# A change to a kernel

A Trainium2 kernel in raw Bass. Each change is traced through the code before it is run; then its result is given, and at the end why.

## The inputs

From the reference program:

~~~python
kernel_name = 'mk_flamingo_gated_d2_seqx_r4_f7f04f'
~~~

The reference program's inputs, by name, type and shape:

~~~text
x: float32 [1, 2048, 256]
ctx_1024: float32 [1, 1601, 256]
mask_BxS2_bf1: bool [1, 1601]
g_xattn: float32 [2]
g_ffn: float32 [2]
L0_xattn_gm: float32 [256]
L0_xattn_bm: float32 [256]
L0_xattn_gl: float32 [256]
L0_xattn_bl: float32 [256]
L0_xattn_Wq: float32 [256, 1024]
L0_xattn_Wk: float32 [256, 1024]
L0_xattn_Wv: float32 [256, 1024]
L0_xattn_Wo: float32 [1024, 256]
L0_ffn_W1: float32 [1024, 256]
L0_ffn_b1: float32 [1024]
L0_ffn_W2: float32 [256, 1024]
L0_ffn_b2: float32 [256]
L0_ffn_scale: float32 []
L1_xattn_Wq: float32 [256, 256]
L1_xattn_bq: float32 [256]
L1_xattn_Wk: float32 [256, 256]
L1_xattn_bk: float32 [256]
L1_xattn_Wv: float32 [256, 256]
L1_xattn_bv: float32 [256]
L1_xattn_Wo: float32 [256, 256]
L1_xattn_bo: float32 [256]
L1_ffn_wqkv: float32 [2, 256, 1536]
L1_ffn_q_scale: float32 [2, 64]
L1_ffn_k_scale: float32 [2, 64]
L1_ffn_wo: float32 [2, 512, 256]
L1_ffn_ln_g: float32 [2, 256]
L1_ffn_ln_b: float32 [2, 256]
L1_ffn_w1: float32 [2, 256, 1364]
L1_ffn_b1: float32 [2, 1364]
L1_ffn_w2: float32 [2, 682, 256]
L1_ffn_b2: float32 [2, 256]
~~~

## The kernel

This version passes the check below. Parts that the changes do not touch are left out, as marked.

~~~python
import numpy as np
import concourse.bass as bass
from concourse import mybir
from contextlib import ExitStack
fp32 = mybir.dt.float32
fp16 = mybir.dt.float16
bf16 = mybir.dt.bfloat16
int32 = mybir.dt.int32
ALU = mybir.AluOpType
ACT = mybir.ActivationFunctionType
AX = mybir.AxisListType
P = 128
S, D = 2048, 256
CTX = 1601
ST = S // P
CT = -(-CTX // P)
CLAST = CTX - (CT - 1) * P
DK = D // P
EPS = 1e-5
BANK = 512
AH, AD = 16, 64
PAIRS = AH // 2
KT = CT + ST
KEYS = KT * P
# ... lines 25 to 28 left out
LEAD = 2
ds = bass.ds
FF_SCALE = 32.0
# ... lines 32 to 34 left out
    return engine.scalar_tensor_tensor(out=lo, in0=x, scalar=FF_SCALE, in1=hi, op0=ALU.mult, op1=ALU.subtract)
def take_hi(engine, hi, x):
    return engine.tensor_copy(hi, x)
def take_lo(engine, lo, x, hi):
    return engine.tensor_tensor(lo, x, hi, ALU.subtract)
# ... lines 40 to 51 left out
class Memory:
    def __init__(self, nc, ctx):
        self.nc, self.ctx, self.sems, self.free = nc, ctx, {}, []
        self.X = self.sbuf("X", [P, ST, D])
        self.ident = self.sbuf("ident", [P, P])
# ... lines 57 to 62 stand in the diff
    def sem(self, name):
        self.sems[name] = self.free.pop() if self.free else self.ctx.enter_context(self.nc.semaphore(name))
        return self.sems[name]
    def give_back(self, prefix, sp):
        ended = [self.sems.pop(name) for name in list(self.sems) if name.startswith(prefix)]
        for sem in ended:
            sp.sem_clear(sem)
        self.free += ended
def token_statistics(nc, m, name, src, T, twice=False, sems=None, loads=None):
    sems = sems or name
    with ExitStack() as own:
        sb = lambda n, s, d=fp32: own.enter_context(nc.sbuf_tensor(f"{name}_{n}", s, d))
        stats = sb("stats", [P, T, 6])
        work = sb("work", [P, 8, T])
        mean, rstd = m.mean[:, 0:T], m.rstd[:, 0:T]
        stats_done, step = m.sem(f"{sems}_stats"), m.sem(f"{sems}_step")
        root_wanted, root_done = m.sem(f"{sems}_rootw"), m.sem(f"{sems}_root")
        with nc.Block() as block:
# ... lines 81 to 85 left out
            def _(dve):
# ... lines 87 to 89 left out
                me, mo = stats[:, :, 1], stats[:, :, 4]
                qe, qo = stats[:, :, 2], stats[:, :, 5]
                done = [0]
                def chain(ins):
                    done[0] += 1
                    ins.then_inc(step, 1)
                    dve.wait_ge(step, done[0])
# ... lines 97 to 130 left out
        normed, transposed, moved = m.sem(f"{sems}_normed"), m.sem(f"{sems}_tr"), m.sem(f"{sems}_mv")
# ... lines 132 to 164 left out
def score_maxima_dve(nc, m, dve, spans, partial, negated, at, row, scored, reduced, base_s, base_r):
    with dve.Fori(0, ST) as t:
        for s, (c0, n) in enumerate(spans):
# ... lines 168 to 173 left out
            nc.vector.tensor_reduce(out, m.PS[:, -(-n // BANK) - 1, 0:w], AX.X, ALU.max).then_inc(reduced, 1)
    dve.wait_ge(reduced, base_r + ST * len(spans))
    nc.vector.tensor_reduce(negated[:], partial[:].rearrange("p s a t -> p t (s a)"), AX.X, ALU.max,
                            negate=True).then_inc(reduced, 1)
    dve.wait_ge(scored, base_s + (ST * len(spans) + 1))
# ... lines 179 to 185 stand in the diff
        aff = sb("aff", [P, 4, DK])
        valid, valid_w = sb("valid", [P, KT]), sb("valid_w", [P, KT])
        aux_k, aux_q = sb("aux_k", [P, KEYS], fp16), sb("aux_q", [P, S], fp16)
        gate_raw = sb("gate_raw", [P, 4])
        mask_in, valid_in = sb("mask", [P, CTX], mybir.dt.uint8), sb("valid_in", [P, CT], mybir.dt.uint8)
        K_hi, K_lo = ([sb(f"K_{part}{e}", [P, KEYS], fp16) for e in range(2)] for part in ("hi", "lo"))
        Q_hi, Q_lo = ([sb(f"Q_{part}{e}", [P, S], fp16) for e in range(2)] for part in ("hi", "lo"))
# ... lines 193 to 197 left out
        w_hi, w_lo = ([sb(f"w{n}_{part}", [P, DK, P], fp16) for n in "qkv"] for part in ("hi", "lo"))
        W_SCALE = 64.0
# ... lines 200 to 205 left out
        inverse, half = sb("inverse", [P, BANK]), sb("half", [P, BANK])
        squares = [[sb(f"squares{j}{i}", [P, BANK], bf16) for i in range(4)] for j in range(2)]
        head_ones = sb("head_ones", [P, 32], bf16)
        peaks, top, bound = sb("peaks", [P, 3]), sb("top", [1, 3]), sb("bound", [1, 1])
# ... lines 210 to 215 stand in the diff
        ctx_tile = lambda t: probs[t // 4][:, t % 4 * D:(t % 4 + 1) * D]
        staged = prob_sums
        NKU, NQU, NVU = -(-KEYS // BANK), S // BANK, -(-KT // 4)
        UNITS, NORMS = NKU + NQU + NVU, NKU + NQU
        CHUNKS = S // BANK
        STEPS = CHUNKS * KT
        MIXES = ST // 2
        SCALE = AD ** -0.5
# ... lines 224 to 259 left out
        mixed, added = (m.sem(f"a_{n}") for n in ("mixed", "added"))
# ... lines 261 to 265 left out
        ident_in, gate_in, small_in, masks_in, aux_in = (m.sem(f"a_{n}") for n in ("ident_in", "gate_in", "small_in", "masks_in", "aux_in"))
        ctx_in, x_in = [m.sem(f"a_ctx_in{i}") for i in range(4)], [m.sem(f"a_x_in{i}") for i in range(2)]
        tail_cleared, ones_done, gate_done, aux_done = (m.sem(f"a_{n}") for n in ("tail_cleared", "ones_done", "gate_done", "aux_done"))
        stats_done, ln_step, root_wanted, root_done = (m.sem(f"a_{n}") for n in ("stats", "ln_step", "root_wanted", "root_done"))
        ln_staged, ln_turned, ln_moved, ln_split = (m.sem(f"a_{n}") for n in ("ln_staged", "ln_turned", "ln_moved", "ln_split"))
        GROUPS = [(0, range(4 * g, min(4 * g + 4, CT)), 4 * g * P) for g in range(-(-CT // 4))]
        CTX_GROUPS = len(GROUPS)
        GROUPS += [(1, range(4 * g, 4 * g + 4), LAT0 + 4 * g * P) for g in range(ST // 4)]
        LN_BANK = 4
# ... lines 275 to 283 left out
        def pairs(engine, pair):
            for i in range(PAIRS):
                pair(i, i % 2, i == 0, i == PAIRS - 1)
        with nc.Block() as block:
            @block.sync
            def _(sp):
# ... lines 290 to 298 left out
                sp.dma_start(m.ident[:], ident_d).then_inc(ident_in, 16)
                for g in range(CTX_GROUPS - 1):
                    sp.dma_start(probs[g][:].rearrange("p (t d) -> p t d", d=D),
                                 ctx_d[4 * g * P:4 * (g + 1) * P, :].rearrange("(t p) d -> p t d", p=P)).then_inc(ctx_in[g], 16)
                sp.wait_ge(tail_cleared, 1)
                sp.dma_start(ctx_tile(CT - 1)[0:CLAST, :], ctx_d[(CT - 1) * P:CTX, :]).then_inc(ctx_in[3], 16)
                for i in range(2):
                    sp.dma_start(m.X[:, 8 * i:8 * i + 8, :],
                                 x_d[8 * i * P:8 * (i + 1) * P, :].rearrange("(t p) d -> p t d", p=P)).then_inc(x_in[i], 16)
                sp.dma_start(aff[:], affines_d).then_inc(small_in, 16)
                sp.dma_start(valid_in[:], valid_d).then_inc(small_in, 16)
                load_w(0)
                sp.dma_start(gate_raw[:], gates_d.partition_broadcast(P)).then_inc(gate_in, 16)
                sp.dma_start(mask_in[32:33, :], mask_d).then_inc(masks_in, 16)
# ... lines 313 to 322 stand in the diff
                nc.gpsimd.memset(ones[:], 1.0)
                nc.gpsimd.memset(head_ones[:], 0.0).then_inc(ones_done, 1)
                pool.wait_ge(ones_done, 1)
                for h in range(2):
                    nc.gpsimd.memset(head_ones[64 * h:64 * h + 64, h:h + 1], 1.0).then_inc(ones_done, 1)
                def split_wo(i):
                    pool.wait_ge(wo_loaded, (i + 1) * 16)
                    if i:
                        pool.wait_ge(mixed, i * MIXES)
                    nc.gpsimd.tensor_scalar(wo[:], wo[:], W_SCALE, None, ALU.mult).then_inc(wo_scaled, 1)
                    pool.wait_ge(wo_scaled, i + 1)
                    take_hi(nc.gpsimd, wo_hi[:], wo[:]).then_inc(wo_hi_done, 1)
                    pool.wait_ge(wo_hi_done, i + 1)
                    take_lo(nc.gpsimd, wo_lo[:], wo[:], wo_hi[:]).then_inc(wo_split, 1)
                def split_heads(i, c):
                    n, cols = i * CHUNKS + c, slice(c * BANK, (c + 1) * BANK)
# ... lines 339 to 511 left out
                def turn_group(G):
                    pe.wait_ge(ln_staged, G + 1)
                    if G >= 2:
                        pe.wait_ge(ln_moved, G - 1)
                    for k in range(DK):
                        for j in range(len(GROUPS[G][1])):
                            last = nc.tensor.transpose(m.PS[:, LN_BANK + 2 * (G % 2) + k, j * P:(j + 1) * P],
                                                       staged[G % 2][:, j * D + k * P:j * D + (k + 1) * P], m.ident[:])
                    last.then_inc(ln_turned, 1)
# ... lines 521 to 568 left out
            def _(act):
# ... lines 570 to 650 left out
                move_group(7)
# ... lines 652 to 654 left out
                nc.scalar.preload_act_table(ACT.Exp)
                pairs(act, pair)
                for j in range(2):
# ... lines 658 to 663 stand in the diff
                def chain(ins):
                    steps[0] += 1
                    ins.then_inc(ln_step, 1)
                    dve.wait_ge(ln_step, steps[0])
                def statistics(kind, tiles):
                    for t in tiles:
                        x = m.X[:, t, :] if kind else ctx_tile(t)
                        nc.vector.bn_stats(stats[kind][:, t, :], x).then_inc(stats_done, 1)
                def variance(kind):
                    dve.wait_ge(stats_done, CT + (ST if kind else 0))
                    w, st = work[kind], stats[kind]
                    me, mo, qe, qo = st[:, :, 1], st[:, :, 4], st[:, :, 2], st[:, :, 5]
# ... lines 676 to 685 left out
                def invert_root(kind, n):
                    dve.wait_ge(root_done, n)
                    chain(nc.vector.reciprocal(means[kind][1][:], work[kind][:, 7, :]))
                def second_norm():
                    w, rstd = work[1], m.rstd[:]
# ... lines 691 to 695 left out
                def invert_second():
                    w, rstd = work[1], m.rstd[:]
# ... lines 698 to 700 left out
                def stage(G):
                    if G >= 2:
                        dve.wait_ge(ln_turned, G - 1)
                    kind, tiles, _ = GROUPS[G]
                    mean, rstd = means[kind]
                    for j, t in enumerate(tiles):
                        x = m.X[:, t, :] if kind else ctx_tile(t)
                        last = nc.vector.tensor_scalar(staged[G % 2][:, j * D:(j + 1) * D], x, mean[:, t:t + 1], rstd[:, t:t + 1],
                                                       ALU.subtract, ALU.mult)
                    last.then_inc(ln_staged, 1)
# ... lines 711 to 921 left out
                bound_of(0)
                take_first([17, 18, 19])
# ... lines 924 to 1006 stand in the diff
                                                    blocks2[:, r].rearrange("p i a -> p (i a)"), start=True, stop=True)
                        last.then_inc(outer, 1)
                def raise_tiles(c, tiles):
                    pe.wait_ge(y_split, c + 1)
                    for t in tiles:
                        pe.wait_ge(w_split, t + 1)
                        if c * HT + t >= 4:
                            pe.wait_ge(acted, c * HT + (t - 3))
                        for k in range(DK):
                            cols, tokens = slice(t * P, (t + 1) * P), slice(c * BANK, (c + 1) * BANK)
                            last = split_matmul(nc, m.PS[:, t % 4, :], (W1_hi[:, k, cols], W1_lo[:, k, cols]),
                                                (yT_hi[:, k, tokens], yT_lo[:, k, tokens]), k == 0, k == DK - 1)
                        last.then_inc(up, 1)
                def lower(c):
                    pe.wait_ge(w_split, HT + 1)
                    for u in range(2):
                        pe.wait_ge(hidden_split, (c + 1) * HT)
                        if c:
                            pe.wait_ge(biased, c * 2)
                        for t in range(2):
                            tokens = slice((2 * u + t) * P, (2 * u + t + 1) * P)
                            for h in range(HT):
                                last = split_matmul(nc, m.PS[:, DOWN + u, t * D:(t + 1) * D],
# ... lines 1030 to 1073 stand in the diff
                def chain(ins):
                    steps[0] += 1
# ... lines 1076 to 1097 stand in the diff
                    for j in range(4):
                        t = g * 4 + j
                        last = nc.vector.tensor_scalar(staged[g % 2][:, j, :], m.X[:, t, :], m.mean[:, t:t + 1],
# ... lines 1101 to 1118 stand in the diff
                                                       op0=ALU.mult, op1=ALU.add).then_inc(updated, 1)
                def split_tokens(c):
                    tokens = slice(c * BANK, (c + 1) * BANK)
                    dve.wait_ge(moved, c + 1)
                    take_hi(nc.vector, yT_hi[:, :, tokens], yT[c % 2][:]).then_inc(y_hi, 1)
                    dve.wait_ge(y_hi, c + 1)
                    take_lo(nc.vector, yT_lo[:, :, tokens], yT[c % 2][:], yT_hi[:, :, tokens]).then_inc(y_split, 1)
                def split_tiles(c, tiles):
                    for t in tiles:
                        n = c * HT + t
                        dve.wait_ge(acted, n + 1)
                        if t == 0 and c >= 2:
                            dve.wait_ge(down, (c - 1) * 2)
                        take_hi(nc.vector, hidden_hi[c % 2][:, t, :], hidden[t % 4][:]).then_inc(hid_hi, 1)
                        dve.wait_ge(hid_hi, n + 1)
                        take_lo(nc.vector, hidden_lo[c % 2][:, t, :], hidden[t % 4][:],
                                hidden_hi[c % 2][:, t, :]).then_inc(hidden_split, 1)
                def output(c):
                    for u in range(2):
                        dve.wait_ge(down, c * 2 + (u + 1))
                        if c:
                            dve.wait_ge(added, c * 2)
                        nc.vector.scalar_tensor_tensor(out=out_b[u][:], in0=m.PS[:, DOWN + u, :], scalar=1 / FF_SCALE,
                                                       in1=b2[:].rearrange("p t d -> p (t d)"), op0=ALU.mult,
                                                       op1=ALU.add).then_inc(biased, 1)
                    for u in range(2):
                        dve.wait_ge(biased, c * 2 + (u + 1))
# ... lines 1146 to 1179 stand in the diff
CH_HEADS, CH_D = 16, 16
GROUP = 4
LH, LD = 8, 64
INNER = LH * LD
class ProjectionWeights:
    SIGNALS = ("w_in", "qkv_scaled", "qkv_hi", "qkv_split")
    PIECES = [(k, slice(c * BANK, (c + 1) * BANK)) for c in range(3) for k in range(DK)]
    def __init__(self, nc, m, sources):
        self.nc, self.sources = nc, sources
        self.hi, self.lo = m.sbuf("qkv_hi", [P, DK, 3 * INNER], fp16), m.sbuf("qkv_lo", [P, DK, 3 * INNER], fp16)
        self.s = {n: m.sem(f"d_{n}") for n in self.SIGNALS}
    def load(self, sp, raw, l):
        sp.dma_start(raw[:], self.sources[l]).then_inc(self.s["w_in"], 16)
# ... lines 1193 to 1195 left out
        for k, cols in self.PIECES:
            x = raw[:, k, cols]
            nc.gpsimd.tensor_scalar(x, x, FF_SCALE, None, ALU.mult).then_inc(s["qkv_scaled"], 1)
        for i, (k, cols) in enumerate(self.PIECES):
            pool.wait_ge(s["qkv_scaled"], l * n + i + 1)
            take_hi(nc.gpsimd, self.hi[:, k, cols], raw[:, k, cols]).then_inc(s["qkv_hi"], 1)
        for i, (k, cols) in enumerate(self.PIECES):
            pool.wait_ge(s["qkv_hi"], l * n + i + 1)
            take_lo(nc.gpsimd, self.lo[:, k, cols], raw[:, k, cols], self.hi[:, k, cols]).then_inc(s["qkv_split"], 1)
def add_projected(nc, m, name, src, w, bias, gate):
    with ExitStack() as own:
        sb = lambda n, s, d=fp32: own.enter_context(nc.sbuf_tensor(f"{name}_{n}", s, d))
        srcT = sb("srcT", [P, DK, S])
        biased_sum = [sb(f"sum{i}", [P, BANK]) for i in range(2)]
        turned, moved, mixed, biased, added = (m.sem(f"{name}_{n}") for n in
# ... lines 1211 to 1248 left out
    def __init__(self, nc, m, own, sources):
        sb = lambda n, s: own.enter_context(nc.sbuf_tensor(f"c_{n}", s, fp32))
        self.sources = sources
        self.cT, self.w = sb("cT", [P, DK * CTX]), sb("wqkv", [P, 3, DK, D])
        self.bqk, self.bv = sb("bqk", [P, 2, 2]), sb("bv", [P, D])
        self.loaded = m.sem("c_loaded")
        self.LOADED = 6 * 16
    def load(self, sp):
        ctxT_d, wq_d, wk_d, wv_d, bqk_d, bv_d = self.sources
# ... lines 1258 to 1262 left out
def narrow_attention(nc, m, ci, rows_d, wo_d, bo_d, q_parts, k_parts, pw):
    SCALE = CH_D ** -0.5
    with ExitStack() as own:
        sb = lambda n, s, d=fp32: own.enter_context(nc.sbuf_tensor(f"c_{n}", s, d))
# ... lines 1267 to 1269 left out
        with ExitStack() as inner:
# ... lines 1271 to 1289 left out
            with ExitStack() as proj:
                sp_ = lambda n, s, d=fp32: proj.enter_context(nc.sbuf_tensor(f"c_{n}", s, d))
# ... lines 1292 to 1307 left out
                    m.sem(f"c_{n}") for n in ("stats", "ln_step", "root_wanted", "root_done"))
# ... lines 1309 to 1358 left out
                        def turn_group(g):
                            pe.wait_ge(staged_done, g + 1)
                            if g >= 2:
                                pe.wait_ge(x_moved, g - 1)
                            for k in range(DK):
                                for j in range(4):
                                    last = nc.tensor.transpose(m.PS[:, TURN_BANK + 2 * (g % 2) + k, j * P:(j + 1) * P],
                                                               staged[g % 2][:, j, k * P:(k + 1) * P], m.ident[:])
                            last.then_inc(x_turned, 1)
# ... lines 1368 to 1424 left out
                        def move_group(g):
                            act.wait_ge(x_turned, g + 1)
                            for k in range(DK):
                                last = nc.scalar.activation(xT[:, k, g * BANK:(g + 1) * BANK],
                                                            m.PS[:, TURN_BANK + 2 * (g % 2) + k, :], ACT.Copy)
                            last.then_inc(x_moved, 1)
# ... lines 1431 to 1447 left out
                        def chain(ins):
                            steps[0] += 1
                            ins.then_inc(ln_step, 1)
                            dve.wait_ge(ln_step, steps[0])
# ... lines 1452 to 1474 left out
                        def stage(g):
                            if g >= 2:
                                dve.wait_ge(x_turned, g - 1)
                            for j in range(4):
                                t = g * 4 + j
                                last = nc.vector.tensor_scalar(staged[g % 2][:, j, :], m.X[:, t, :], m.mean[:, t:t + 1],
                                                               m.rstd[:, t:t + 1], ALU.subtract, ALU.mult)
                            last.then_inc(staged_done, 1)
# ... lines 1483 to 1692 left out
GT = -(-HID // P)
# ... lines 1694 to 1706 left out
    def __init__(self, sb):
        self.tables, self.scales = sb("tables", [P, 2, ST, 2, LD]), sb("scales", [P, 2, 2, LD])
        self.masks, self.wo = sb("masks", [P, 2, 2 * P]), sb("wo", [P, 4, D])
        self.w1_hi, self.w1_lo = sb("w1_hi", [P, DK, 2, GT, P], fp16), sb("w1_lo", [P, DK, 2, GT, P], fp16)
        self.w2_hi, self.w2_lo = sb("w2_hi", [P, GT, D], fp16), sb("w2_lo", [P, GT, D], fp16)
        self.raw = [sb(f"raw{i}", [P, BANK]) for i in range(RAW)]
        self.b1, self.b2, self.aff = sb("b1", [P, 2, GT]), sb("b2", [P, 2, D]), sb("aff", [P, 2, DK])
# ... lines 1714 to 1721 left out
    for part in range(W1_PARTS + W2_PARTS):
# ... lines 1723 to 1731 left out
def windowed_attention(nc, m, name, Z, tn, pw, wm, w, l, s):
    base = l * ST
    with ExitStack() as own:
        sb = lambda n, sh, d=fp32: own.enter_context(nc.sbuf_tensor(f"{name}_{n}", sh, d))
# ... lines 1736 to 1759 left out
        with nc.Block() as block:
# ... lines 1761 to 2133 left out
            def _(pool):
# ... lines 2135 to 2163 left out
                def root(w):
# ... lines 2165 to 2168 left out
                    squared, first, product, step, inverse_root, limited = (norms[:, i, :] for i in range(6))
# ... lines 2170 to 2201 left out
FFN_SIGNALS = LN_PARTS + ("up", "acted", "gated", "hid_hi", "hidden_split", "down", "biased", "f_added", "ffn_in", "raw0_in",
                          "raw1_in", "raw2_in", "w_hi", "w_split", "b1_scaled")
CH = S // BANK
DOWN_BANK = 4
class ShiftedNorm:
# ... lines 2207 to 2213 stand in the diff
        self.hT_hi, self.hT_lo = ([sb(f"hT_{part}{i}", [P, DK, BANK], fp16) for i in range(2)] for part in ("hi", "lo"))
        self.steps = 0
    def after(self, engine, sem, count):
        if count > 0:
            engine.wait_ge(self.s[sem], count)
    def copy_first_half(self, pool, l, c):
        self.after(pool, "added", l * ST + 4 * c + 4)
        self.after(pool, "h_turned", l * CH + c - 1)
        self.nc.gpsimd.tensor_copy(self.shifted[c % 2][:, :, 0:P], self.Z[:, 4 * c:4 * c + 4, 0:P]).then_inc(self.s["first_half"], 1)
    def shift_half(self, pe, l, c):
        nc, bank = self.nc, self.m.PS[:, self.SHIFT_BANKS[c], :]
# ... lines 2225 to 2230 left out
        first = 1 if c == 0 else 0
# ... lines 2232 to 2260 left out
    def chain(self, dve, ins):
        self.steps += 1
        ins.then_inc(self.s["step"], 1)
        dve.wait_ge(self.s["step"], self.steps)
    def statistics(self, dve, l, c):
        nc, stats, work = self.nc, self.stats, self.work
# ... lines 2267 to 2271 left out
        me, mo, qe, qo = stats[:, :, 1], stats[:, :, 4], stats[:, :, 2], stats[:, :, 5]
# ... lines 2273 to 2279 left out
        self.chain(dve, nc.vector.scalar_tensor_tensor(out=work[:, 5, :], in0=work[:, 2, :], scalar=1.0 / D,
                                                       in1=work[:, 3, :], op0=ALU.mult, op1=ALU.add))
        nc.vector.tensor_tensor(work[:, 6, :], work[:, 4, :], work[:, 5, :], ALU.add).then_inc(self.s["root_wanted"], 1)
    def stage(self, dve, l, c):
        nc = self.nc
        dve.wait_ge(self.s["root_done"], l * CH + c + 1)
        self.chain(dve, nc.vector.reciprocal(self.rstd[:], self.work[:, 7, :]))
        for j in range(4):
            x = self.shifted[c % 2][:, j, :]
            last = nc.vector.tensor_scalar(x, x, self.mean[:, j:j + 1], self.rstd[:, j:j + 1], ALU.subtract, ALU.mult)
        last.then_inc(self.s["staged"], 1)
# ... lines 2291 to 2300 left out
        sb = lambda n, sh, d=fp32: own.enter_context(nc.sbuf_tensor(f"{name}_{n}", sh, d))
        w1_hi, w1_lo, w2_hi, w2_lo = wm.w1_hi, wm.w1_lo, wm.w2_hi, wm.w2_lo
        b1, b2, aff = wm.b1, wm.b2, wm.aff
# ... lines 2304 to 2306 left out
        gelus = [sb(f"gelu{i}", [P, BANK]) for i in range(2)]
# ... lines 2308 to 2473 left out
        sb = lambda n, sh, d=fp32: own.enter_context(nc.sbuf_tensor(f"d_{n}", sh, d))
# ... lines 2475 to 2497 left out
LAYER_INPUTS = ("wqkv", "scales", "wo", "w1", "b1", "w2", "b2", "aff")
def flamingo_blocks(nc, d):
    q_parts = [nc.dram_tensor(f"q_part{i}", (P, DK, S), fp16, kind="Internal").ap() for i in range(2)]
    k_parts = [nc.dram_tensor(f"k_part{i}", (P, DK, CTX), fp16, kind="Internal").ap() for i in range(2)]
# ... lines 2502 to 2513 stand in the diff
    f = np.float32
    half = np.arange(0, LD, 2, dtype=f)
    inv_freq = (f(1.0) / f(10000.0) ** (half / f(LD))).astype(f)
    pos = np.arange(S, dtype=f)
    angle = np.tile((pos[:, None] * inv_freq[None, :]).astype(f), 2)
    base = ((half + f(0.4 * LD)) / f(1.4 * LD)).astype(f)
    power = ((pos - S // 2) / f(P // 2)).astype(f)
    scale = np.tile((base[None, :] ** power[:, None]).astype(f), 2)
# ... lines 2522 to 2524 left out
def window_masks():
    i, j = np.arange(P)[:, None], np.arange(P)[None, :]
    big = np.float32(-1e30)
    mask = np.zeros((P, 2, 2 * P), np.float32)
# ... lines 2529 to 2532 left out
def lay_out(a):
    rows = lambda w, n: w.reshape(n, P, -1).transpose(1, 0, 2)
    col = lambda v: v.reshape(-1, P).T
    twice = lambda v: np.stack([v, v])
    d = dict(x=a["x"][0], ident=np.eye(P, dtype=np.float32), gates=np.concatenate([a["g_xattn"], a["g_ffn"]]),
             ctx=a["ctx_1024"][0], mask=a["mask_BxS2_bf1"].view(np.uint8), ctxT=rows(a["ctx_1024"][0].T, DK),
             rotary=rotary_tables(), masks=window_masks())
    aux_k, aux_q = np.zeros((P, KEYS), np.float16), np.zeros((P, S), np.float16)
# ... lines 2541 to 2560 left out
        w1, b1 = np.zeros((D, 2, GT * P), np.float32), np.zeros((2, GT * P), np.float32)
# ... lines 2562 to 2581 left out
~~~

## The check

Each version is built for the chip and then run in the instruction-level simulator with its race detector on. The run must end, and the outputs must be finite and agree with the reference within bounds. A version can fail by a data race, a semaphore race, a deadlock, NaN or inf, wrong values, a read of memory that it has not written, or a refusal by the build. The simulator fills memory that was never written with NaN and refuses most reads of bytes that still belong to an earlier tile.

## Change 1, to the kernel above

~~~diff
--- before.py
+++ after.py
@@ -57,6 +57,7 @@
         self.gate = self.sbuf("gate", [P, 4])
         self.mean = self.sbuf("mean", [P, ST])
         self.rstd = self.sbuf("rstd", [P, ST])
+        self.spare = self.sbuf("spare", [P, 2, 1024])
         self.PS = ctx.enter_context(nc.psum_tensor("PS", [P, 8, BANK], fp32))
     def sbuf(self, name, shape, dtype=fp32):
         return self.ctx.enter_context(self.nc.sbuf_tensor(name, shape, dtype))
@@ -179,7 +180,35 @@
     for a, r in zip(at, row):
         last = nc.vector.tensor_copy(r, m.PS[a:a + 1, 0:4, :].rearrange("p b c -> p (b c)"))
     last.then_inc(reduced, 1)
-def context_attention(nc, m, x_d, ident_d, gates_d, ctx_d, mask_d, valid_d, aux_k_d, aux_q_d, affines_d, wq_d, wk_d, wv_d, wo_d):
+class LoraStart:
+    PAIRED, GROUPS = 8, 3
+    def __init__(self, nc, m, w1_d, scale_d, ident_d):
+        self.nc, self.w1_d, self.scale_d, self.ident_d = nc, w1_d, scale_d, ident_d
+        rows = self.GROUPS * self.PAIRED
+        self.W1T = m.spare[:]
+        self.pairs = m.sbuf("lora_pairs", [rows, 2, D], fp16)
+        self.mask, self.scale = m.sbuf("lora_mask", [rows, 8]), m.sbuf("lora_scale", [P, 1])
+        self.w1_in, self.small_in, self.pairs_in, self.scaled = (
+            m.sem(f"b_{n}") for n in ("w1_in", "small_in", "pairs_in", "scaled"))
+        self.scale_ready, self.first_done, self.first_hi, self.first_split = (
+            m.sem(f"b_{n}") for n in ("scale_ready", "first", "first_hi", "first_split"))
+        self.SMALL_IN, self.PAIRS_IN = (self.GROUPS + 1) * 16, 2 * self.GROUPS * 16
+    def load_small(self, sp):
+        n = self.PAIRED
+        sp.dma_start(self.scale[:], self.scale_d.partition_broadcast(P)).then_inc(self.small_in, 16)
+        for g in range(self.GROUPS):
+            sp.dma_start(self.mask[g * n:(g + 1) * n, :], self.ident_d[0:n, 0:8]).then_inc(self.small_in, 16)
+    def load_weight(self, sp):
+        sp.dma_start(self.W1T, self.w1_d).then_inc(self.w1_in, 16)
+    def lay_pairs(self, sp, parts):
+        n = self.PAIRED
+        sp.wait_ge(self.first_split, 1)
+        for g, chosen in enumerate(((0, 1), (1, 0), (0, 0))):
+            for o, part in enumerate(chosen):
+                sp.dma_start(self.pairs[g * n:(g + 1) * n, o, :],
+                             parts[1 + o:1 + o + 2 * n:2, part, :]).then_inc(self.pairs_in, 16)
+        sp.wait_ge(self.pairs_in, self.PAIRS_IN)
+def context_attention(nc, m, lora, x_d, ident_d, gates_d, ctx_d, mask_d, valid_d, aux_k_d, aux_q_d, affines_d, wq_d, wk_d, wv_d, wo_d):
     with ExitStack() as own:
         sb = lambda n, s, d=fp32: own.enter_context(nc.sbuf_tensor(f"a_{n}", s, d))
         kv_hi, kv_lo = sb("kv_hi", [P, DK, KEYS], fp16), sb("kv_lo", [P, DK, KEYS], fp16)
@@ -210,6 +239,8 @@
         passed = sb("passed", [1, 2])
         spans = [(0, 4 * BANK), (4 * BANK, KEYS - 4 * BANK)]
         partial, negated = sb("partial", [P, len(spans), 2, ST]), sb("negated", [P, ST])
+        first, first_parts = sb("first", [P, D]), sb("first_parts", [P, 2, D], fp16)
+        head_stats, head_work = sb("head_stats", [P, 4, 6]), sb("head_work", [P, 8, 4])
         stats = [sb(f"stats{i}", [P, n, 6]) for i, n in enumerate((CT, ST))]
         work = [sb(f"work{i}", [P, 8, n]) for i, n in enumerate((CT, ST))]
         means = [(sb("ctx_mean", [P, CT]), sb("ctx_rstd", [P, CT])), (m.mean, m.rstd)]
@@ -313,10 +344,13 @@
                 sp.dma_start(mask_in[96:97, :], mask_d).then_inc(masks_in, 16)
                 sp.dma_start(aux_k[:], aux_k_d).then_inc(aux_in, 16)
                 sp.dma_start(aux_q[:], aux_q_d).then_inc(aux_in, 16)
+                lora.load_small(sp)
                 for i in range(PAIRS - 1):
                     load_w(i + 1)
                     load_wo(i)
                 load_wo(PAIRS - 1)
+                lora.load_weight(sp)
+                lora.lay_pairs(sp, first_parts)
             @block.gpsimd
             def _(pool):
                 nc.gpsimd.memset(ctx_tile(CT - 1), 0.0).then_inc(tail_cleared, 1)
@@ -658,6 +692,11 @@
                     cols = slice((CHUNKS - 1) * BANK + j * 2 * P, (CHUNKS - 1) * BANK + (j + 1) * 2 * P)
                     act.wait_ge(heads_done, PAIRS * CHUNKS + j)
                     nc.scalar.activation(heads_hi[:, cols], heads_outT[:, cols], ACT.Copy).then_inc(last_hi, 1)
+                nc.scalar.preload_act_table(ACT.Sqrt)
+                act.wait_ge(lora.w1_in, 16)
+                nc.scalar.activation(lora.W1T, lora.W1T, ACT.Copy, scale=FF_SCALE).then_inc(lora.scaled, 1)
+                act.wait_ge(root_wanted, 4)
+                nc.scalar.activation(head_work[:, 7, :], head_work[:, 6, :], ACT.Sqrt).then_inc(root_done, 1)
             @block.vector
             def _(dve):
                 steps = [0]
@@ -924,83 +963,112 @@
                 dve.wait_ge(gate_done, 1)
                 nc.vector.tensor_scalar(mix_gate[:], m.gate[:, 0:1], 1.0 / W_SCALE, None, ALU.mult).then_inc(mix_gate_done, 1)
                 dve.wait_ge(mix_gate_done, 1)
+                dve.wait_ge(lora.small_in, lora.SMALL_IN)
+                nc.vector.tensor_scalar(lora.scale[:], lora.scale[:], FF_SCALE, None, ALU.mult).then_inc(lora.scale_ready, 1)
                 dve.wait_ge(bounded, 1)
                 pairs(dve, pair)
                 for j in range(PARTS + 1):
                     invert(PAIRS - 1, CHUNKS - 1, j)
                 for half_chunk in range(2):
                     scale_half(half_chunk)
+                def measure_first():
+                    dve.wait_ge(added, (PAIRS - 1) * MIXES + 2)
+                    for t in range(4):
+                        last = nc.vector.bn_stats(head_stats[:, t, :], m.X[:, t, :])
+                    chain(last)
+                    me, mo, qe, qo = (head_stats[:, :, i] for i in (1, 4, 2, 5))
+                    nc.vector.tensor_tensor(head_work[:, 0, :], me, mo, ALU.add)
+                    nc.vector.tensor_tensor(head_work[:, 1, :], me, mo, ALU.subtract)
+                    nc.vector.tensor_tensor(head_work[:, 2, :], qe, qo, ALU.add)
+                    chain(nc.vector.memset(head_work[:, 3, :], EPS))
+                    nc.vector.tensor_scalar(m.mean[:, 0:4], head_work[:, 0, :], 0.5, None, ALU.mult)
+                    nc.vector.scalar_tensor_tensor(out=head_work[:, 4, :], in0=head_work[:, 1, :], scalar=0.25,
+                                                   in1=head_work[:, 1, :], op0=ALU.mult, op1=ALU.mult)
+                    chain(nc.vector.scalar_tensor_tensor(out=head_work[:, 5, :], in0=head_work[:, 2, :], scalar=1.0 / D,
+                                                         in1=head_work[:, 3, :], op0=ALU.mult, op1=ALU.add))
+                    nc.vector.tensor_tensor(head_work[:, 6, :], head_work[:, 4, :], head_work[:, 5, :],
+                                            ALU.add).then_inc(root_wanted, 1)
+                def norm_first():
+                    dve.wait_ge(root_done, 4)
+                    chain(nc.vector.reciprocal(m.rstd[:, 0:4], head_work[:, 7, :]))
+                    nc.vector.tensor_scalar(first[:], m.X[:, 0, :], m.mean[:, 0:1], m.rstd[:, 0:1],
+                                            ALU.subtract, ALU.mult).then_inc(lora.first_done, 1)
+                    dve.wait_ge(lora.first_done, 1)
+                    take_hi(nc.vector, first_parts[:, 0, :], first[:]).then_inc(lora.first_hi, 1)
+                    dve.wait_ge(lora.first_hi, 1)
+                    take_lo(nc.vector, first_parts[:, 1, :], first[:], first_parts[:, 0, :]).then_inc(lora.first_split, 1)
                 for u, bank in enumerate(LAST_MIX_BANKS):
                     add(PAIRS - 1, u, bank)
+                    if u == 1:
+                        measure_first()
+                    if u == 3:
+                        norm_first()
 H = 1024
 HT = H // P
-def lora_ffn(nc, m, w1_d, b1_d, w2_d, b2_d, scale_d, prefetch):
+def lora_ffn(nc, m, lora, b1_d, w2_d, b2_d, prefetch):
     CH = S // BANK
-    PAIRED = 8
+    ROWS = lora.GROUPS * lora.PAIRED
+    UPDATES = (0, 2, 1, 3, 4, 5, 6, 7)
     with ExitStack() as own:
         sb = lambda n, s, d=fp32: own.enter_context(nc.sbuf_tensor(f"b_{n}", s, d))
-        W1T, W2T = sb("W1T", [P, DK, H]), sb("W2T", [P, HT, D])
-        b1, b2, scale = sb("b1", [P, HT]), sb("b2", [P, 2, D]), sb("scale", [P, 1])
-        stats, work = sb("stats", [P, ST, 6]), sb("work", [P, 8, ST])
+        W1T, W2T = lora.W1T, sb("W2T", [P, HT, D])
+        b1, b2, scale, pairs = sb("b1", [P, HT]), sb("b2", [P, 2, D]), lora.scale, lora.pairs
+        KNOWN, REST = 4, ST - 4
+        stats, work = sb("stats", [P, REST, 6]), sb("work", [P, 8, REST])
         staged = [sb(f"staged{i}", [P, 4, D]) for i in range(2)]
         yT = [sb(f"yT{i}", [P, DK, BANK]) for i in range(2)]
-        first, pairs = sb("first", [P, D]), sb("pairs", [PAIRED, 2, D])
-        blocks1, blocks2 = sb("blocks1", [PAIRED, 4, D]), sb("blocks2", [PAIRED, 4, 4, D // 4])
+        blocks1, blocks2 = sb("blocks1", [ROWS, 4, D], fp16), sb("blocks2", [ROWS, 4, 4, D // 4], fp16)
         hidden = [sb(f"hidden{i}", [P, BANK]) for i in range(4)]
         hidden_hi, hidden_lo = ([sb(f"hidden_{part}{i}", [P, HT, BANK], fp16) for i in range(2)] for part in ("hi", "lo"))
         W1_hi, W2_hi, yT_hi = sb("W1_hi", [P, DK, H], fp16), sb("W2_hi", [P, HT, D], fp16), sb("yT_hi", [P, DK, S], fp16)
         W1_lo, W2_lo, yT_lo = sb("W1_lo", [P, DK, H], fp16), sb("W2_lo", [P, HT, D], fp16), sb("yT_lo", [P, DK, S], fp16)
         out_b = [sb(f"out{i}", [P, BANK]) for i in range(2)]
-        w1_in, w2_in, scaled = (m.sem(f"b_{n}") for n in ("w1_in", "w2_in", "scaled"))
-        loaded, first_done, pairs_in = m.sem("b_loaded"), m.sem("b_first"), m.sem("b_pairs")
+        w2_in, loaded, scaled = m.sem("b_w2_in"), m.sem("b_loaded"), lora.scaled
         stats_done, ln_step, root_wanted, root_done = (m.sem(f"b_{n}") for n in ("stats", "ln_step", "root_wanted", "root_done"))
         staged_done, turned, moved = (m.sem(f"b_{n}") for n in ("staged", "turned", "moved"))
         blocked, outer, updated = (m.sem(f"b_{n}") for n in ("blocked", "outer", "updated"))
         up, acted, down, biased, added = (m.sem(f"b_{n}") for n in ("up", "acted", "down", "biased", "added"))
         w_hi, w_split, y_hi, y_split, hid_hi, hidden_split = (
             m.sem(f"b_{n}") for n in ("w_hi", "w_split", "y_hi", "y_split", "hid_hi", "hidden_split"))
-        LN_BANK, DOWN = 4, 4
+        LN_BANKS, DOWN = (4, 6, 6, 6), 4
         with nc.Block() as block:
             @block.sync
             def _(sp):
-                sp.dma_start(W1T[:], w1_d).then_inc(w1_in, 16)
                 sp.dma_start(W2T[:], w2_d).then_inc(w2_in, 16)
                 sp.dma_start(b1[:], b1_d).then_inc(loaded, 16)
                 sp.dma_start(b2[:], b2_d.partition_broadcast(P)).then_inc(loaded, 16)
-                sp.dma_start(scale[:], scale_d.partition_broadcast(P)).then_inc(loaded, 16)
-                sp.wait_ge(first_done, 1)
-                sp.dma_start(pairs[:], first[1:2 * PAIRED + 1, :]).then_inc(pairs_in, 16)
                 prefetch(sp)
                 m.give_back("a_", sp)
             @block.gpsimd
             def _(pool):
-                pool.wait_ge(w_hi, 1)
                 for t in range(HT):
                     cols = slice(t * P, (t + 1) * P)
+                    pool.wait_ge(w_hi, 2 if t < HT // 2 else 4)
                     take_lo(nc.gpsimd, W1_lo[:, :, cols], W1T[:, :, cols], W1_hi[:, :, cols]).then_inc(w_split, 1)
-                pool.wait_ge(w_hi, 2)
+                pool.wait_ge(w_hi, 5)
                 take_lo(nc.gpsimd, W2_lo[:], W2T[:], W2_hi[:]).then_inc(w_split, 1)
             @block.tensor
             def _(pe):
                 def turn_group(g):
                     pe.wait_ge(staged_done, g + 1)
-                    if g >= 2:
-                        pe.wait_ge(moved, g - 1)
+                    if g == 2:
+                        pe.wait_ge(updated, 8)
+                    if g == 3:
+                        pe.wait_ge(moved, 3)
                     for k in range(DK):
                         for j in range(4):
-                            last = nc.tensor.transpose(m.PS[:, LN_BANK + 2 * (g % 2) + k, j * P:(j + 1) * P],
+                            last = nc.tensor.transpose(m.PS[:, LN_BANKS[g] + k, j * P:(j + 1) * P],
                                                        staged[g % 2][:, j, k * P:(k + 1) * P], m.ident[:])
                     last.then_inc(turned, 1)
                 def outer1():
-                    pe.wait_ge(pairs_in, 16)
                     pe.wait_ge(blocked, 1)
-                    for u in range(4):
+                    for u in UPDATES[0:4]:
                         k, i = u // 2, 2 * (u % 2)
                         nc.tensor.matmul(m.PS[:, u, :], pairs[:, 1, k * P:(k + 1) * P],
                                          blocks1[:, i:i + 2, :].rearrange("p i d -> p (i d)"), start=True, stop=True).then_inc(outer, 1)
                 def outer2():
                     pe.wait_ge(blocked, 5)
-                    pe.wait_ge(moved, CH)
+                    pe.wait_ge(moved, 2)
                     for r in range(4):
                         for half in range(2):
                             last = nc.tensor.matmul(m.PS[:, 4 + r, half * D:(half + 1) * D], pairs[:, 1, half * P:(half + 1) * P],
@@ -1030,44 +1098,65 @@
                                                     (hidden_hi[c % 2][:, h, tokens], hidden_lo[c % 2][:, h, tokens]),
                                                     (W2_hi[:, h, :], W2_lo[:, h, :]), h == 0, h == HT - 1)
                         last.then_inc(down, 1)
+                outer1()
                 turn_group(0)
+                raise_tiles(0, range(HT // 2))
                 turn_group(1)
-                outer1()
-                turn_group(2)
-                turn_group(3)
-                raise_tiles(0, range(LEAD))
                 outer2()
                 for c in range(CH):
-                    raise_tiles(c, range(LEAD, HT))
+                    raise_tiles(c, range(LEAD if c else HT // 2, HT))
                     if c + 1 < CH:
                         raise_tiles(c + 1, range(LEAD))
+                    if c == 0:
+                        turn_group(2)
                     lower(c)
+                    if c == 0:
+                        turn_group(3)
             @block.scalar
             def _(act):
-                def scale_weights(w, w_in):
-                    act.wait_ge(w_in, 16)
-                    nc.scalar.activation(w[:], w[:], ACT.Copy, scale=FF_SCALE).then_inc(scaled, 1)
-                nc.scalar.preload_act_table(ACT.Sqrt)
-                scale_weights(W1T, w1_in)
-                act.wait_ge(root_wanted, 1)
-                nc.scalar.activation(work[:, 7, :], work[:, 6, :], ACT.Sqrt).then_inc(root_done, 1)
-                scale_weights(W2T, w2_in)
-                nc.scalar.preload_act_table(ACT.Gelu)
-                for g in range(CH):
+                def move_group(g):
                     act.wait_ge(turned, g + 1)
                     if g >= 2:
                         act.wait_ge(y_split, g - 1)
                     for k in range(DK):
-                        last = nc.scalar.activation(yT[g % 2][:, k, :], m.PS[:, LN_BANK + 2 * (g % 2) + k, :], ACT.Copy)
+                        last = nc.scalar.activation(yT[g % 2][:, k, :], m.PS[:, LN_BANKS[g] + k, :], ACT.Copy)
                     last.then_inc(moved, 1)
-                for c in range(CH):
-                    for t in range(HT):
+                def take_w1_hi(j):
+                    act.wait_ge(updated, j + 1)
+                    k, half = UPDATES[j] // 2, UPDATES[j] % 2
+                    cols = slice(half * BANK, (half + 1) * BANK)
+                    nc.scalar.activation(W1_hi[:, k, cols], W1T[:, k, cols], ACT.Copy).then_inc(w_hi, 1)
+                def gelus(c, tiles):
+                    for t in tiles:
                         n = c * HT + t
                         act.wait_ge(up, n + 1)
                         if n >= 4:
                             act.wait_ge(hidden_split, n - 3)
                         nc.scalar.activation(hidden[t % 4][:], m.PS[:, t % 4, :], ACT.Gelu, bias=b1[:, t:t + 1],
                                              scale=1 / FF_SCALE).then_inc(acted, 1)
+                take_w1_hi(0)
+                take_w1_hi(1)
+                move_group(0)
+                take_w1_hi(2)
+                take_w1_hi(3)
+                act.wait_ge(w2_in, 16)
+                nc.scalar.activation(W2T[:], W2T[:], ACT.Copy, scale=FF_SCALE).then_inc(scaled, 1)
+                act.wait_ge(root_wanted, 1)
+                nc.scalar.activation(work[:, 7, :], work[:, 6, :], ACT.Sqrt).then_inc(root_done, 1)
+                nc.scalar.preload_act_table(ACT.Gelu)
+                act.wait_ge(loaded, 32)
+                gelus(0, range(LEAD))
+                move_group(1)
+                gelus(0, range(LEAD, HT // 2))
+                act.wait_ge(updated, 8)
+                nc.scalar.activation(W2_hi[:], W2T[:], ACT.Copy).then_inc(w_hi, 1)
+                gelus(0, range(HT // 2, HT))
+                gelus(1, range(LEAD))
+                move_group(2)
+                move_group(3)
+                gelus(1, range(LEAD, HT))
+                for c in range(2, CH):
+                    gelus(c, range(HT))
             @block.vector
             def _(dve):
                 steps = [0]
@@ -1076,22 +1165,23 @@
                     ins.then_inc(ln_step, 1)
                     dve.wait_ge(ln_step, steps[0])
                 def statistics():
-                    for t in range(ST):
-                        nc.vector.bn_stats(stats[:, t, :], m.X[:, t, :]).then_inc(stats_done, 1)
-                    dve.wait_ge(stats_done, ST)
+                    for t in range(REST):
+                        nc.vector.bn_stats(stats[:, t, :], m.X[:, KNOWN + t, :]).then_inc(stats_done, 1)
+                    dve.wait_ge(stats_done, REST)
                     me, mo, qe, qo = stats[:, :, 1], stats[:, :, 4], stats[:, :, 2], stats[:, :, 5]
                     nc.vector.tensor_tensor(work[:, 0, :], me, mo, ALU.add)
                     nc.vector.tensor_tensor(work[:, 1, :], me, mo, ALU.subtract)
                     nc.vector.tensor_tensor(work[:, 2, :], qe, qo, ALU.add)
                     chain(nc.vector.memset(work[:, 3, :], EPS))
-                    nc.vector.tensor_scalar(m.mean[:], work[:, 0, :], 0.5, None, ALU.mult)
+                    nc.vector.tensor_scalar(m.mean[:, KNOWN:ST], work[:, 0, :], 0.5, None, ALU.mult)
                     nc.vector.scalar_tensor_tensor(out=work[:, 4, :], in0=work[:, 1, :], scalar=0.25, in1=work[:, 1, :],
                                                    op0=ALU.mult, op1=ALU.mult)
                     chain(nc.vector.scalar_tensor_tensor(out=work[:, 5, :], in0=work[:, 2, :], scalar=1.0 / D,
                                                          in1=work[:, 3, :], op0=ALU.mult, op1=ALU.add))
                     nc.vector.tensor_tensor(work[:, 6, :], work[:, 4, :], work[:, 5, :], ALU.add).then_inc(root_wanted, 1)
+                def invert_root():
                     dve.wait_ge(root_done, 1)
-                    chain(nc.vector.reciprocal(m.rstd[:], work[:, 7, :]))
+                    chain(nc.vector.reciprocal(m.rstd[:, KNOWN:ST], work[:, 7, :]))
                 def stage(g):
                     if g >= 2:
                         dve.wait_ge(turned, g - 1)
@@ -1101,18 +1191,19 @@
                                                        m.rstd[:, t:t + 1], ALU.subtract, ALU.mult)
                     last.then_inc(staged_done, 1)
                 def place_blocks1():
-                    dve.wait_ge(pairs_in, 16)
-                    nc.vector.tensor_tensor(blocks1[:], pairs[:, 0:1, :].to_broadcast([PAIRED, 4, D]),
-                                            m.ident[0:PAIRED, 0:4].unsqueeze(2).to_broadcast([PAIRED, 4, D]),
+                    dve.wait_ge(lora.pairs_in, lora.PAIRS_IN)
+                    nc.vector.tensor_tensor(blocks1[:], pairs[:, 0:1, :].to_broadcast([ROWS, 4, D]),
+                                            lora.mask[:, 0:4].unsqueeze(2).to_broadcast([ROWS, 4, D]),
                                             ALU.mult).then_inc(blocked, 1)
                 def place_blocks2():
                     for r in range(4):
                         nc.vector.tensor_tensor(
-                            blocks2[:, r], pairs[:, 0:1, :].rearrange("p o (a r) -> p o r a", r=4)[:, :, r, :].to_broadcast([PAIRED, 4, D // 4]),
-                            m.ident[0:PAIRED, 4:8].unsqueeze(2).to_broadcast([PAIRED, 4, D // 4]), ALU.mult).then_inc(blocked, 1)
-                def update(us):
-                    for u in us:
-                        dve.wait_ge(outer, u + 1)
+                            blocks2[:, r], pairs[:, 0:1, :].rearrange("p o (a r) -> p o r a", r=4)[:, :, r, :].to_broadcast([ROWS, 4, D // 4]),
+                            lora.mask[:, 4:8].unsqueeze(2).to_broadcast([ROWS, 4, D // 4]), ALU.mult).then_inc(blocked, 1)
+                def update(places):
+                    for j in places:
+                        u = UPDATES[j]
+                        dve.wait_ge(outer, j + 1)
                         w = (W1T[:, u // 2, (u % 2) * BANK:(u % 2 + 1) * BANK] if u < 4 else
                              W2T[:, 2 * (u - 4):2 * (u - 4) + 2, :].rearrange("p t o -> p (t o)"))
                         nc.vector.scalar_tensor_tensor(out=w, in0=m.PS[:, u, :], scalar=scale[:], in1=w,
@@ -1146,34 +1237,31 @@
                         x = m.X[:, c * 4 + 2 * u:c * 4 + 2 * u + 2, :].rearrange("p t d -> p (t d)")
                         nc.vector.scalar_tensor_tensor(out=x, in0=out_b[u][:], scalar=m.gate[:, 2:3], in1=x,
                                                        op0=ALU.mult, op1=ALU.add).then_inc(added, 1)
+                place_blocks1()
+                stage(0)
+                dve.wait_ge(scaled, 1)
+                dve.wait_ge(lora.scale_ready, 1)
+                update(range(2))
+                split_tokens(0)
+                update(range(2, 4))
                 statistics()
-                nc.vector.tensor_scalar(first[:], m.X[:, 0, :], m.mean[:, 0:1], m.rstd[:, 0:1],
-                                        ALU.subtract, ALU.mult).then_inc(first_done, 1)
-                stage(0)
+                place_blocks2()
+                invert_root()
                 stage(1)
-                place_blocks1()
+                split_tiles(0, range(LEAD))
+                dve.wait_ge(scaled, 2)
+                split_tokens(1)
+                update(range(4, 8))
+                split_tiles(0, range(LEAD, HT // 2))
                 stage(2)
+                split_tiles(0, range(HT // 2, HT))
+                split_tiles(1, range(LEAD))
                 stage(3)
-                dve.wait_ge(loaded, 48)
-                nc.vector.tensor_scalar(scale[:], scale[:], FF_SCALE, None, ALU.mult).then_inc(updated, 1)
-                dve.wait_ge(updated, 1)
-                dve.wait_ge(scaled, 2)
-                update(range(1))
-                split_tokens(0)
-                update(range(1, 4))
-                dve.wait_ge(updated, 5)
-                take_hi(nc.vector, W1_hi[:], W1T[:]).then_inc(w_hi, 1)
-                place_blocks2()
-                split_tokens(1)
-                split_tiles(0, range(LEAD))
-                update(range(4, 8))
-                dve.wait_ge(updated, 9)
-                take_hi(nc.vector, W2_hi[:], W2T[:]).then_inc(w_hi, 1)
                 split_tokens(2)
-                for c in range(CH):
+                output(0)
+                split_tokens(3)
+                for c in range(1, CH):
                     split_tiles(c, range(LEAD, HT))
-                    if c == 0:
-                        split_tokens(3)
                     if c + 1 < CH:
                         split_tiles(c + 1, range(LEAD))
                     output(c)
@@ -2207,7 +2295,7 @@
     SHIFT_BANKS, H_BANKS = (0, 1, 6, 6), (0, 6, 6, 6)
     def __init__(self, nc, m, sb, Z, shift, wm, s):
         self.nc, self.m, self.Z, self.shift, self.wm, self.s = nc, m, Z, shift, wm, s
-        self.shifted = [sb(f"shifted{i}", [P, 4, D]) for i in range(2)]
+        self.shifted = [m.spare[:, i, :].rearrange("p (j d) -> p j d", d=D) for i in range(2)]
         self.stats, self.work = sb("stats", [P, 4, 6]), sb("work", [P, 8, 4])
         self.mean, self.rstd = sb("mean", [P, 4]), sb("rstd", [P, 4])
         self.hT = sb("hT", [P, DK, BANK])
@@ -2502,12 +2590,13 @@
     layers = [{n: d[f"l1f_{n}{l}"] for n in LAYER_INPUTS} for l in range(DEPTH)]
     with ExitStack() as ctx:
         m = Memory(nc, ctx)
-        context_attention(nc, m, d["x"], d["ident"], d["gates"], d["ctx"], d["mask"], d["valid"], d["aux_k"], d["aux_q"],
+        lora = LoraStart(nc, m, d["l0f_w1"], d["l0f_scale"], d["ident"])
+        context_attention(nc, m, lora, d["x"], d["ident"], d["gates"], d["ctx"], d["mask"], d["valid"], d["aux_k"], d["aux_q"],
                           d["l0x_aff"], d["l0x_wq"], d["l0x_wk"], d["l0x_wv"], d["l0x_wo"])
         pw = ProjectionWeights(nc, m, [w["wqkv"] for w in layers])
         with ExitStack() as early:
             ci = ContextInputs(nc, m, early, [d[n] for n in ("ctxT", "l1x_wq", "l1x_wk", "l1x_wv", "l1x_bqk", "l1x_bv")])
-            lora_ffn(nc, m, d["l0f_w1"], d["l0f_b1"], d["l0f_w2"], d["l0f_b2"], d["l0f_scale"], ci.load)
+            lora_ffn(nc, m, lora, d["l0f_b1"], d["l0f_w2"], d["l0f_b2"], ci.load)
             narrow_attention(nc, m, ci, d["op_rows"], d["l1x_wo"], d["l1x_bo"], q_parts, k_parts, pw)
         local_transformer(nc, m, dict(rotary=d["rotary"], masks=d["masks"]), layers, pw, d["out"])
 def rotary_tables():
~~~

### Trace

1. Hunks in order.
- `Memory`: new `m.spare` [P,2,1024] fp32.
- `LoraStart`: `W1T` aliases `m.spare`; `pairs` [24,2,D] fp16, `mask`, `scale`; eight `b_` semaphores; loads on SP.
- `context_attention`: new `first`, `first_parts`, `head_stats`, `head_work`; SP loads; ACT scales W1T and takes a fourth root; DVE runs `measure_first` and `norm_first`.
- `lora_ffn`: fp16 blocks over 24 rows, `UPDATES`, `LN_BANKS` (4,6,6,6), reordered PE, ACT and DVE streams, changed `w_hi` waits on Pool; the initial `updated` increment and `dve.wait_ge(loaded, 48)` are removed.
- `ShiftedNorm.shifted` aliases `m.spare`; call sites change.

2. Space. Persistent additions: 8192 + 1024 + 32 + 4 = 9252 B. Additions in `context_attention`: 1024 + 1024 + 96 + 128 = 2272 B. The attention phase therefore grows by 11524 B. Its printed buffers: KEYS = 29·128 = 3712, so one fp16 key row is 7424 B. `kv_hi/lo` 29696, K 29696, Q 16384, aux 11520, X 16384, squares 8192, inverse and half 4096, weights 3072: about 119 KiB. The other allocations are left out, so the total cannot be formed.

3. Loads in the attention block. `small_in`: one scale DMA plus three mask DMAs give 64 = `(GROUPS + 1) * 16`, and DVE waits for the full count. `pairs_in`: six DMAs give 96 = `PAIRS_IN`. SP reaches `lora.load_weight` after `load_wo(PAIRS - 1)`; ACT waits `lora.w1_in, 16` before scaling. `m.spare` has no earlier user, so the DMA is its first access.

4. `lay_pairs` indices. o=0 reads partitions 1:17:2 (1,3,…,15); o=1 reads 2:18:2 (2,…,16). The old DMA of `first[1:17]` into [8,2,D] put rows 1+2p and 2+2p in the same places. The matmul contracts 24 rows of `pairs[:,1]` against blocks built from `pairs[:,0]`. Group (0,1) gives hi·lo, (1,0) gives lo·hi, (0,0) gives hi·hi, so only lo·lo is dropped. Multiplying by a 0/1 mask is exact in fp16. Is a partition step of 2 legal? The Trainium skill, "DMA: Bandwidth & Descriptors", says the DMA takes its partition from dim 0 only, and the step is in dim 0 here. Whether the builder accepts a step of 2 there the Trainium skill does not say, and this stays a residual risk.

5. `measure_first`. MIXES = 8, and the wait is `added ≥ 7*8 + 2 = 58`, after `add` for u = 0 and 1. Eight mixes cover 16 tiles, which suggests tiles 0–3; the body of `add` is left out. `chain` orders bn_stats → sums → mean and squares → `root_wanted`. The root counts 4 presume three earlier roots; `invert_root` and `invert_second` fit that, but their call lines are left out. ACT waits `root_wanted, 4`, DVE waits `root_done, 4`, then `first_done`, `first_hi` and `first_split` chain the normalise, hi and lo steps. SP waits `first_split, 1` and then `pairs_in` 96 before the block ends, so `first_parts` is read before it is freed.

6. Does the ACT tail deadlock? ACT's `last_hi` increments come before its new waits. `w1_in` needs SP past `load_wo(7)`, which belongs to an earlier pair. DVE's adds for u = 2, 3 need only PE work that preceded the change. No cycle appears in the printed lines.

7. Counts of `updated`. With the seed increment gone, `updated` counts 1..8 for places j = 0..7. `take_w1_hi(j)` waits j+1 and copies k = UPDATES[j]//2, half = UPDATES[j]%2: j0 (0,0), j1 (1,0), j2 (0,1), j3 (1,1). Pool tiles t<4 (columns 0–511) wait `w_hi` 2; the others wait 4; W2 waits 5, the `W2_hi` copy after `updated, 8`. `w_split` runs 1..9, matching `w_split, HT + 1`. `outer` counts banks 0,2,1,3 then 4..7, and `update` waits j+1 for bank UPDATES[j]. `scaled` reaches 1 in attention and 2 at the W2 scale, and DVE waits 2 before `update(range(4, 8))`. All of these agree.

8. PSUM banks 0–3. outer1 writes them and update reads them. `raise_tiles(0, 0..3)` rewrites bank t after `w_split ≥ t+1`, which implies `w_hi` 2, that is `updated` 2: banks 0 and 2 are read. Is bank 1 free for t=1? PE first waits `y_split, 1`, but `split_tokens(0)` comes before `update(range(2, 4))` on DVE. So `y_split` 1 says nothing about update j=2, which reads bank 1, or j=3, which reads bank 3.

9. The Pool route for t=1: `pool.wait_ge(w_hi, 2)` for t=0..3, then `w_split` 1..4. `w_hi` 2 comes from `take_w1_hi(1)`, which waits `updated, 2`. Nothing in that chain includes `updated` 3 or 4. The guard `if c * HT + t >= 4` is false for c=0, t=1 and t=3. PE's earlier `turn_group(0)` waits `staged_done` 1, which DVE gives before any update. The printed `raise_tiles` holds no other wait.

10. In the old code `w_split` followed `w_hi` 1, which followed `dve.wait_ge(updated, 5)`: all four W1 updates were done. That order is removed. Now `split_matmul(nc, m.PS[:, 1, :], …)` on PE and `scalar_tensor_tensor(in0=m.PS[:, 1, :])` on DVE have no semaphore between them, and the same holds for bank 3. Correction to test: `y_split` 1 needs `moved` 1 from ACT's `move_group(0)`, which comes before `take_w1_hi(2)`, so ACT adds nothing either. After `y_split` 1, DVE starts reading bank 1 while PE runs tile 0 in bank 0 and then tile 1 in bank 1. The Trainium skill, "PSUM — Partial Sum Buffer", counts a TensorE write with a VectorE read on one bank × quadrant as a collision. The write after read is unordered on every schedule.

11. Banks 4–7. Group 0 uses 4–5 and group 1 uses 6–7; outer2 waits `moved, 2`. Group 2 waits `updated, 8`, and group 3 waits `moved, 3`. `lower(0)` writes 4–5 after group 2 on PE, so after `updated` 8. These close.

12. Progress. Gelus 0,1 follow Sqrt, which needs `statistics`. `stage(1)` gives `turned` 2 after tiles 0–3 of PE, which need no `acted`. `move_group(1)` follows, gelus 2,3 have no `hidden_split` wait, and outer2 has `blocked` 5. PE's `raise_tiles(1, 0..1)` needs `acted` 5, 6 and `y_split` 2, both reachable. `move_group(3)` needs `lower(0)`, which needs `hidden_split` 8, given before `stage(3)`. `raise_tiles(2)` needs `y_split` 3, given after `moved` 3. No cycle.

13. `b1` and `b2`. ACT waits `loaded, 32`, the full count of both DMAs. DVE's `output` reads `b2` after `down`, which follows `acted` through `hidden_split`, so the order is transitive. `shifted` reuses `m.spare` two stages later, and `copy_first_half` writes its columns 0:P before use.

14. Weighing. The certain fault is the unordered PE rewrite of banks 1 and 3 in `raise_tiles(0, range(HT // 2))` against DVE's `update(range(2, 4))`. A refusal for space or for the stepped DMA would come earlier, but the printed lines do not establish one. The forecast is a data race in PSUM.

Verdict before the run: it fails with a data race (chance of passing: 6 in 100).

### Result

The version failed with a data race.

~~~text
PsumBankConflict: PSUM bank conflict (core 0): PE WRITE(PS) and the earlier DVE READ(PS) both use PSUM bank 1, partitions 0-31, and nothing orders them: the earlier instruction is DVE instruction #1712 and engine PE is only synchronized with DVE instructions through #1711.
Prior Instruction I-66991 : DVE TensorScalarPtr wait:S[b_outer]>=3 out=[dt.float32@spare_set+512:[[2048, 128], [1, 512]]] in=[dt.float32@PS_set+512:[[4096, 128], [1, 512]], dt.float32@lora_scale_set:[[1, 128], [1, 1]], dt.float32@spare_set+512:[[2048, 128], [1, 512]]] op0=AluOpType.mult reverse0=False op1=AluOpType.add reverse1=False apply_transpose=False is_tensor_scalar_addr=False is_scalar_tensor_tensor=True is_tensor_tensor_scan=False negate_second_output=False  update:S[b_updated]++1
Current Instruction I-66156 :  PE Matmult wait:S[b_w_split]>=2 out=[dt.float32@PS_set+512:[[4096, 128], [1, 512]]] in=[dt.float16@b_yT_hi_set:[[4096, 128], [1, 512]], dt.float16@b_W1_lo_set+128:[[2048, 128], [1, 128]]] start_tensor_calc=True stop_tensor_calc=False tile_size=(128, 128) tile_position=(0, 0) 
~~~

## Trying a fix

Steps 8 to 10 found this. The `b_outer` ≥ 3 read of PSUM bank 1 is place j=2; PE's `b_w_split` ≥ 2 write is tile 1. Bank 3 has the same gap. Each first write needs its own bank's `updated` count, so PE's wait belongs in `raise_tiles`.

~~~diff
--- before.py
+++ after.py
@@ -1081,4 +1081,6 @@
                         if c * HT + t >= 4:
                             pe.wait_ge(acted, c * HT + (t - 3))
+                        else:
+                            pe.wait_ge(updated, UPDATES.index(t) + 1)
                         for k in range(DK):
                             cols, tokens = slice(t * P, (t + 1) * P), slice(c * BANK, (c + 1) * BANK)
~~~

Tiles 0, 1, 2, 3 now wait for `updated` 1, 3, 2, 4, the counts after DVE reads those banks. The four updates need only `outer` 1 to 4 and `split_tokens(0)`, all reachable from PE work already issued, so no cycle arises. Later `updated` increments follow the counted ones on DVE. Buffers and totals stay the same. What remains is a fault hidden later in the reordered streams or in left-out lines. Chance of passing: 86 in 100.

The patched version passed the check.

The run confirms that the waits order the rewrites of banks 1 and 3; the patched version was not run on a chip. It cures the fault and gives up only the unsafe early start of tiles 1 and 3, which also holds back what PE runs behind them, tile 2 included. For t = 0 and 2, `w_split` already implied the count. Another place: `split_tokens(0)` moved after `update(range(2, 4))`. "Need only `outer` 1 to 4 and `split_tokens(0)`" is false: `dve.wait_ge(scaled, 1)` and `dve.wait_ge(lora.scale_ready, 1)` stand before them, and `split_tokens(0)` needs ACT's `moved` 1.

## Why change 1 failed

The passing kernel also ran matmuls into banks 0 and 1 early, but its `w_split` followed `w_hi` 1, which followed `dve.wait_ge(updated, 5)`. The rule is in the Trainium skill, "PSUM — Partial Sum Buffer": a semaphore must order two engines on one bank × quadrant. A chip would be exposed too: an overlap raises a collision error with wrong reads, and a late read adds the matmul result, multiplied by `scale`, into W1T.

The trace in hindsight. Steps 8 to 10 decided it, and they hold. Bank 3 is the same fault, unreported, and the added wait covers it with `updated` 4. Two side steps are false, and neither touches the verdict. In step 2 the listed buffers add up to 119040 B, about 116 KiB, not 119 KiB. In step 6 `load_wo(7)` is `load_wo(PAIRS - 1)`, the load for the last pair, not for an earlier one.

Steps 2, 5 and 6 rested on left-out lines (other allocations, the body of `add`, the root call sites, `load_wo`) and step 4 on unknown builder behaviour. The patched version leaves those lines alone, so the build accepts the space and the DMA with a partition step of 2, and the root count 4 holds in the simulator. The stepped DMA was not run on a chip.

To carry over. When a wait that covered a whole set of PSUM reads is split into partial counts so that matmuls start earlier, list for each rewritten bank which semaphore value proves its last read done, and check that the writer's waits reach that value.
